# Moving the self-attention QKV and cross-attention query projections from fp32 to three-pass split fp16 matmuls

A Trainium2 kernel in raw Bass, reviewed for correctness before it was run.

## The reference

~~~python
import numpy as np
import jax
import jax.numpy as jnp
def _softmax(x, axis=-1):
    return jax.nn.softmax(x, axis=axis)
def _gelu(x):
    return jax.nn.gelu(x, approximate=True)
def _silu(x):
    return jax.nn.silu(x)
def _sigmoid(x):
    return jax.nn.sigmoid(x)
def _layernorm(x, axis=-1, eps=1e-05):
    m = jnp.mean(x, axis=axis, keepdims=True)
    v = jnp.var(x, axis=axis, keepdims=True)
    return (x - m) / jnp.sqrt(v + eps)
def _scatter_add(tgt, idx, src, axis=0):
    return tgt.at[idx].add(src)
def _segment_sum(src, seg, n):
    return jax.ops.segment_sum(src, seg, n)
kernel_name = 'mk_decoder_preln_d1_seqx_r4_4fdc66'
def setup_inputs(seed: int=0):
    np.random.seed(seed)
    _w = jnp.asarray
    def _rec_inputs():
        import jax
        import jax.numpy as jnp
        _rk = jax.random.key(seed)
        x = 7.22e-05 + 1 * jax.random.normal(jax.random.fold_in(_rk, 1), (16, 256, 256), jnp.float32)
        _lenS = 256 - jax.random.randint(jax.random.fold_in(_rk, 7), (16,), 0, max(1, 256 // 4) + 1, jnp.int32)
        _lenS2 = 77 - jax.random.randint(jax.random.fold_in(_rk, 8), (16,), 0, max(1, 77 // 4) + 1, jnp.int32)
        _ctx_1024P = jax.random.normal(jax.random.fold_in(_rk, 11), (16, 16, 256), jnp.float32)
        _ctx_1024c = jax.random.dirichlet(jax.random.fold_in(_rk, 511), 0.3 * jnp.ones((16,), jnp.float32), (16, 77))
        _ctx_1024t = jnp.einsum('bsk,bkd->bsd', _ctx_1024c, _ctx_1024P)
        _ctx_1024t = _ctx_1024t * jax.lax.rsqrt(jnp.mean(jnp.square(_ctx_1024t)) + 1e-12) * 0.953939
        ctx_1024 = 4.13588e-05 + 0.999923 * (_ctx_1024t + 0.3 * jax.random.normal(jax.random.fold_in(_rk, 611), (16, 77, 256), jnp.float32))
        return (x, ctx_1024)
    x, ctx_1024 = _rec_inputs()
    def _L0_attn_setup():
        import jax, jax.numpy as jnp
        import numpy as np
        EPS = 1e-06
        key = jax.random.key(seed)
        kx, kw = jax.random.split(key)
        B, L, D = (4, 2048, 256)
        x = jax.random.normal(kx, (B, L, D), dtype=jnp.float32)
        W = jax.random.normal(kw, (D, 3 * D), dtype=jnp.float32) * 0.02
        return {'x': x, 'W': W}
    _L0_attn_all = _L0_attn_setup()
    _L0_attn_in = {k: v for k, v in _L0_attn_all.items() if k in ('W',)}
    del _L0_attn_all
    def _L0_xattn_setup():
        import jax, jax.numpy as jnp
        import numpy as np
        B, LQ, LK = (4, 512, 512)
        DQ, DK, DO = (256, 256, 256)
        key = jax.random.key(seed)
        ks = jax.random.split(key, 9)
        s = 0.02
        return {'query_input': jax.random.normal(ks[0], (B, LQ, DQ), jnp.float32), 'key_input': jax.random.normal(ks[1], (B, LK, DK), jnp.float32), 'value_input': jax.random.normal(ks[2], (B, LK, DK), jnp.float32), 'Wq': jax.random.normal(ks[3], (DQ, DO), jnp.float32) * s, 'bq': jax.random.normal(ks[4], (DO,), jnp.float32) * s, 'Wk': jax.random.normal(ks[5], (DK, DO), jnp.float32) * s, 'bk': jax.random.normal(ks[6], (DO,), jnp.float32) * s, 'Wv': jax.random.normal(ks[7], (DK, DO), jnp.float32) * s, 'bv': jax.random.normal(ks[8], (DO,), jnp.float32) * s}
    _L0_xattn_all = _L0_xattn_setup()
    _L0_xattn_in = {k: v for k, v in _L0_xattn_all.items() if k in ('Wq', 'bq', 'Wk', 'bk', 'Wv', 'bv')}
    del _L0_xattn_all
    def _L0_ffn_setup():
        import jax, jax.numpy as jnp
        import numpy as np
        import math
        N_EMBD = 256
        HIDDEN = 4 * N_EMBD
        N_EXPERTS = 8
        TOP_K = 2
        B, T = (4, 512)
        def new_gelu(x):
            c = math.sqrt(2.0 / math.pi)
            return 0.5 * x * (1.0 + jnp.tanh(c * (x + 0.044715 * x * x * x)))
        def _moe_forward(x, Wfc_s, bfc_s, Wproj_s, bproj_s, Wr, Wfc, bfc, Wproj, bproj):
            Bb, Tt, C = x.shape
            xf = x.reshape(Bb * Tt, C)
            N = Bb * Tt
            shared = new_gelu(xf @ Wfc_s + bfc_s) @ Wproj_s + bproj_s
            logits = xf @ Wr
            probs = jax.nn.softmax(logits, axis=-1)
            topk_p, topk_i = jax.lax.top_k(probs, TOP_K)
            topk_p = topk_p / jnp.sum(topk_p, axis=-1, keepdims=True)
            gate = jnp.zeros((N, N_EXPERTS), dtype=xf.dtype)
            gate = gate.at[jnp.arange(N)[:, None], topk_i].add(topk_p)
            routed = jnp.zeros_like(xf)
            for e in range(N_EXPERTS):
                h = new_gelu(xf @ Wfc[e] + bfc[e]) @ Wproj[e] + bproj[e]
                routed = routed + h * gate[:, e:e + 1]
            return (shared + routed).reshape(Bb, Tt, C)
        key = jax.random.key(seed)
        ks = jax.random.split(key, 10)
        s = 0.02
        return {'x': jax.random.normal(ks[0], (B, T, N_EMBD), dtype=jnp.float32), 'Wfc_s': jax.random.normal(ks[1], (N_EMBD, HIDDEN), dtype=jnp.float32) * s, 'bfc_s': jnp.zeros((HIDDEN,), dtype=jnp.float32), 'Wproj_s': jax.random.normal(ks[2], (HIDDEN, N_EMBD), dtype=jnp.float32) * s, 'bproj_s': jnp.zeros((N_EMBD,), dtype=jnp.float32), 'Wr': jax.random.normal(ks[3], (N_EMBD, N_EXPERTS), dtype=jnp.float32) * s, 'Wfc': jax.random.normal(ks[4], (N_EXPERTS, N_EMBD, HIDDEN), dtype=jnp.float32) * s, 'bfc': jnp.zeros((N_EXPERTS, HIDDEN), dtype=jnp.float32), 'Wproj': jax.random.normal(ks[5], (N_EXPERTS, HIDDEN, N_EMBD), dtype=jnp.float32) * s, 'bproj': jnp.zeros((N_EXPERTS, N_EMBD), dtype=jnp.float32)}
    _L0_ffn_all = _L0_ffn_setup()
    _L0_ffn_in = {k: v for k, v in _L0_ffn_all.items() if k in ('Wfc_s', 'bfc_s', 'Wproj_s', 'bproj_s', 'Wr', 'Wfc', 'bfc', 'Wproj', 'bproj')}
    del _L0_ffn_all
    return {'x': x, 'ctx_1024': ctx_1024, 'L0_attn_W': _L0_attn_in['W'], 'L0_xattn_Wq': _L0_xattn_in['Wq'], 'L0_xattn_bq': _L0_xattn_in['bq'], 'L0_xattn_Wk': _L0_xattn_in['Wk'], 'L0_xattn_bk': _L0_xattn_in['bk'], 'L0_xattn_Wv': _L0_xattn_in['Wv'], 'L0_xattn_bv': _L0_xattn_in['bv'], 'L0_ffn_Wfc_s': _L0_ffn_in['Wfc_s'], 'L0_ffn_bfc_s': _L0_ffn_in['bfc_s'], 'L0_ffn_Wproj_s': _L0_ffn_in['Wproj_s'], 'L0_ffn_bproj_s': _L0_ffn_in['bproj_s'], 'L0_ffn_Wr': _L0_ffn_in['Wr'], 'L0_ffn_Wfc': _L0_ffn_in['Wfc'], 'L0_ffn_bfc': _L0_ffn_in['bfc'], 'L0_ffn_Wproj': _L0_ffn_in['Wproj'], 'L0_ffn_bproj': _L0_ffn_in['bproj']}
def reference(x, ctx_1024, L0_attn_W, L0_xattn_Wq, L0_xattn_bq, L0_xattn_Wk, L0_xattn_bk, L0_xattn_Wv, L0_xattn_bv, L0_ffn_Wfc_s, L0_ffn_bfc_s, L0_ffn_Wproj_s, L0_ffn_bproj_s, L0_ffn_Wr, L0_ffn_Wfc, L0_ffn_bfc, L0_ffn_Wproj, L0_ffn_bproj):
    import jax
    import jax.numpy as jnp
    def _L0_attn_ref(x, W):
        import jax, jax.numpy as jnp
        import numpy as np
        EPS = 1e-06
        D = x.shape[-1]
        qkv = x @ W
        q, k, v = jnp.split(qkv, 3, axis=-1)
        q = jax.nn.elu(q) + 1.0
        k = jax.nn.elu(k) + 1.0
        KV = jnp.einsum('bld,blh->bhd', k, v)
        k_sum = k.sum(axis=1)
        Z = 1.0 / (jnp.einsum('bld,bd->bl', q, k_sum) + EPS)
        V = jnp.einsum('bld,bhd,bl->blh', q, KV, Z)
        return V
    def _L0_xattn_ref(query_input, key_input, value_input, Wq, bq, Wk, bk, Wv, bv):
        import jax, jax.numpy as jnp
        import numpy as np
        B, LQ, LK = (4, 512, 512)
        DQ, DK, DO = (256, 256, 256)
        scale = jnp.asarray(DO, query_input.dtype) ** 0.5
        q = query_input @ Wq + bq
        k = key_input @ Wk + bk
        v = value_input @ Wv + bv
        attn = jnp.einsum('bqd,bkd->bqk', q, k) / scale
        attn = jax.nn.softmax(attn, axis=-1)
        return jnp.einsum('bqk,bkd->bqd', attn, v)
    def _L0_ffn_ref(x, Wfc_s, bfc_s, Wproj_s, bproj_s, Wr, Wfc, bfc, Wproj, bproj):
        import jax, jax.numpy as jnp
        import numpy as np
        import math
        N_EMBD = 256
        HIDDEN = 4 * N_EMBD
        N_EXPERTS = 8
        TOP_K = 2
        B, T = (4, 512)
        def new_gelu(x):
            c = math.sqrt(2.0 / math.pi)
            return 0.5 * x * (1.0 + jnp.tanh(c * (x + 0.044715 * x * x * x)))
        def _moe_forward(x, Wfc_s, bfc_s, Wproj_s, bproj_s, Wr, Wfc, bfc, Wproj, bproj):
            Bb, Tt, C = x.shape
            xf = x.reshape(Bb * Tt, C)
            N = Bb * Tt
            shared = new_gelu(xf @ Wfc_s + bfc_s) @ Wproj_s + bproj_s
            logits = xf @ Wr
            probs = jax.nn.softmax(logits, axis=-1)
            topk_p, topk_i = jax.lax.top_k(probs, TOP_K)
            topk_p = topk_p / jnp.sum(topk_p, axis=-1, keepdims=True)
            gate = jnp.zeros((N, N_EXPERTS), dtype=xf.dtype)
            gate = gate.at[jnp.arange(N)[:, None], topk_i].add(topk_p)
            routed = jnp.zeros_like(xf)
            for e in range(N_EXPERTS):
                h = new_gelu(xf @ Wfc[e] + bfc[e]) @ Wproj[e] + bproj[e]
                routed = routed + h * gate[:, e:e + 1]
            return (shared + routed).reshape(Bb, Tt, C)
        return _moe_forward(x, Wfc_s, bfc_s, Wproj_s, bproj_s, Wr, Wfc, bfc, Wproj, bproj)
    x = x + _L0_attn_ref(_layernorm(x, axis=-1), L0_attn_W)
    x = x + _L0_xattn_ref(_layernorm(x, axis=-1), ctx_1024, ctx_1024, L0_xattn_Wq, L0_xattn_bq, L0_xattn_Wk, L0_xattn_bk, L0_xattn_Wv, L0_xattn_bv)
    x = x + _L0_ffn_ref(_layernorm(x, axis=-1), L0_ffn_Wfc_s, L0_ffn_bfc_s, L0_ffn_Wproj_s, L0_ffn_bproj_s, L0_ffn_Wr, L0_ffn_Wfc, L0_ffn_bfc, L0_ffn_Wproj, L0_ffn_bproj)
    return x
_drawn_inputs = setup_inputs
def setup_inputs(seed=0):
    import zlib
    import numpy as np
    out = dict(_drawn_inputs(seed))
    spreads = {'L0_ffn_bfc_s': (0.0, 0.1),
     'L0_ffn_bproj_s': (0.0, 0.1),
     'L0_ffn_bfc': (0.0, 0.327),
     'L0_ffn_bproj': (0.0, 0.1)}
    factors = {'L0_xattn_Wq': 6.103, 'L0_xattn_bq': 8.0, 'L0_xattn_Wk': 6.236, 'L0_xattn_bk': 8.0}
    for name, (base, spread) in spreads.items():
        noise = np.random.default_rng([zlib.crc32(name.encode()), seed]).standard_normal(out[name].shape)
        drawn = base * np.exp(spread * noise) if base else spread * noise
        out[name] = jnp.asarray(drawn.astype(out[name].dtype))
    for name, factor in factors.items():
        out[name] = (out[name] * factor).astype(out[name].dtype)
    return out
~~~

## The kernel before

This version passed the check below.

Parts that the change does not touch are left out, as marked.

~~~python
from contextlib import ExitStack
import concourse.bass as bass
from concourse import mybir
F32 = mybir.dt.float32
F16 = mybir.dt.float16
I32 = mybir.dt.int32
U32 = mybir.dt.uint32
ALU = mybir.AluOpType
ACT = mybir.ActivationFunctionType
AX = mybir.AxisListType
ds = bass.ds
P = 128
LN_EPS = 1e-5
ATTN_EPS = 1e-6
W_SCALE = 256.0
A_SCALE = 16.0
UNSCALE = 1.0 / (W_SCALE * A_SCALE)
LAG = 4
def decoder_layer(nc, x, ctx_in, attn_w, wq_in, bq_in, wk_in, bk_in, wv_in, bv_in,
                  fc_s, bfc_s, proj_s, bproj_s, wr_in, fc, bfc, proj, bproj, out):
    B, S, D = x.shape
    CK = ctx_in.shape[1]
    E, _, H = fc.shape
    T = B * S
    TB = S // P
    TILES = T // P
    DK = D // P
    FC = H // P
    BLK = S
    NSH = T // BLK
    NRT = 2 * T // BLK + E - 1
    NBLK = NSH + NRT
    ROW = D + E + 1
    HALVES = 2 * (E + 1)
    SCALE = float(D) ** -0.5
    PADS = 3
    PAD_STEPS = NRT // PADS
    assert NRT % PADS == 0 and PAD_STEPS == B - 3
    assert S == 256 and D == 256 and H == 1024 and CK <= P
    rows_dram = nc.dram_tensor("rows_by_expert", [NRT * BLK, ROW], F32).ap()
    x2_dram = nc.dram_tensor("x2_residual", [T, D], F32).ap()
# ... lines 42 to 45 left out
    with ExitStack() as stack:
        def sb(name, shape, dt):
            return stack.enter_context(nc.sbuf_tensor(name, shape, dt))
        def pb(name, shape, dt=F32):
            return stack.enter_context(nc.psum_tensor(name, shape, dt))
        def sem(name):
            return stack.enter_context(nc.semaphore(name))
# ... lines 53 to 86 left out
        FW = ROW * TB + 512 + 1024 + 512 + 1024 + 512 + 256
        fbuf = sb("expert_buffers", [P, FW], F32)
        at = [0]
        def cut(n):
            at[0] += n
            return fbuf[:, at[0] - n:at[0]]
        xrow = cut(ROW * TB).rearrange("p (t w) -> p t w", t=TB)
        x2blk = cut(512).rearrange("p (t n) -> p t n", t=TB)
        xT = [cut(512).bitcast(F16).rearrange("p (k l n) -> p k l n", k=DK, l=2) for _ in range(2)]
        g32 = [cut(256) for _ in range(2)]
        gs = [cut(256).bitcast(F16).rearrange("p (l n) -> p l n", l=2) for _ in range(4)]
        ybuf = cut(512).rearrange("p (t n) -> p t n", t=TB)
        b2blk = cut(256)
# ... lines 100 to 103 left out
        tail2 = w2[:, last:last + 4 * 2048].bitcast(F32)
        regions = [[tail1, 0, 4096], [tail2, 0, 4096], [fbuf, 0, FW]]
        def lend(n, pattern=None, **dims):
            for r in regions:
                if r[2] - r[1] >= n:
                    r[1] += n
                    ap = r[0][:, r[1] - n:r[1]]
                    return ap.rearrange(pattern, **dims) if pattern else ap
            raise ValueError("no room")
        wqkv = lend(DK * 3 * D, "p (k n) -> p k n", k=DK)
        wq = lend(DK * D, "p (k n) -> p k n", k=DK)
        wk = lend(DK * D, "p (k n) -> p k n", k=DK)
        wv = lend(DK * D, "p (k n) -> p k n", k=DK)
        xn = [lend(TB * D, "p (t n) -> p t n", t=TB) for _ in range(3)]
        xnT = [lend(DK * S, "p (k n) -> p k n", k=DK) for _ in range(3)]
        expk = lend(TB * D, "p (t n) -> p t n", t=TB)
        expq = lend(DK * S, "p (k n) -> p k n", k=DK)
        kfeat = lend(TB * D, "p (t n) -> p t n", t=TB)
        qfeatT = lend(DK * S, "p (k n) -> p k n", k=DK)
        q2T = lend(DK * S, "p (k n) -> p k n", k=DK)
        vones = lend(TB * (D + 1), "p (t n) -> p t n", t=TB)
        state = lend(DK * (D + 1), "p (k n) -> p k n", k=DK)
        ctx_sb = lend(D)
        ctxT = lend(DK * CK, "p (k n) -> p k n", k=DK)
        k2T = lend(DK * CK, "p (k n) -> p k n", k=DK)
        v2 = lend(D)
        bv = lend(D)
        prob = lend(TB * CK, "p (t n) -> p t n", t=TB)
        probT = lend(S)
        wr = lend(DK * E, "p (k n) -> p k n", k=DK)
        pad_row = lend(ROW)
        bias_rows = lend(P)
        route = [[tail2, 0, 4096]]
        def scratch(n):
            route[0][1] += n
            return tail2[:, route[0][1] - n:route[0][1]]
        TE = TILES * E
        def te(ap):
            return ap.rearrange("p (t e) -> p t e", e=E)
        hot = [te(scratch(TE)) for _ in range(2)]
        gated = te(scratch(TE))
        picked = scratch(TE).bitcast(F16)[:, 0:TE]
        iota_te = te(scratch(TE))
        iota_i = scratch(TE).bitcast(I32)
# ... lines 148 to 169 left out
        bank0 = pb("bank0", [P, 512])
        bank_kv = pb("bank_kv", [P, 2, 512])
        bank3 = pb("bank3", [P, 512])
        bank_st = pb("bank_st", [P, 2, 512])
        bank6 = pb("bank6", [P, 512])
        bank7 = pb("bank7", [P, 512])
        tr = bank0[:, :].rearrange("p (k n) -> p k n", k=DK)
        qps = bank3[:, :].rearrange("p (k n) -> p k n", k=DK)
        q2ps = bank6[:, :].rearrange("p (k n) -> p k n", k=DK)
        ctxT_ps = bank7[:, 0:DK * CK].rearrange("p (k n) -> p k n", k=DK)
        k2T_ps = bank7[:, 256:256 + DK * CK].rearrange("p (k n) -> p k n", k=DK)
        v2_ps = bank7[:, 0:D]
        sc_ps = bank7[:, 0:TB * CK].rearrange("p (t n) -> p t n", t=TB)
        pT_ps = bank7[:, 0:S]
        pv_ps = bank_kv[:, 0, :].rearrange("p (t n) -> p t n", t=TB)
        lg_ps = bank_kv[:, 1, 0:TB * E].rearrange("p (t n) -> p t n", t=TB)
        count_ps = bank6[:, :].rearrange("p (j n) -> p j n", j=2)
        hid = [bank0, bank3]
        ypair = [bank_kv, bank_st]
        rowT_ps = bank7[:, :].bitcast(F16)
        s = {}
        for name in ("wqkv_loaded const_loaded x_loaded ctx_loaded w1_loaded w2_loaded x2_stored pads_stored "
                     "ident16_set ones_set ident_set pow_set biasT_done bias_ready "
                     "sums_step stats_step var_ready rstd_ready xn1_ready xn2_ready xn3_ready "
                     "t1_done t2_done t3_done t1_copied t2_copied t3_copied "
                     "kv_done q_done expk_ready v_copied expq_ready reluk_ready reluq_ready kfeat_ready qfeat_ready "
                     "state_done state_copied attn_done z_step x1_ready "
                     "ctxT_done ctxT_copied k2v2_done k2_ready v2_ready q2_done q2_ready "
                     "scores_done smax_step smax_ready p_ready rinv_ready pT_done pT_copied pv_done x2_ready "
                     "logits_done logits_copied max_step top_step top_ready hi_step xf_ready w_hi w_lo "
                     "route_step route_iota last_hi last_lo exp_gate counts_done picked_ready routed rows_sent "
                     "up_done gelu_done g_hi g_ready down_done y_read y_ready rowT_done xT_ready "
                     "meta_taken carried xrow_loaded x2blk_loaded b2_loaded y_stored y_added").split():
            s[name] = sem(name)
        block = stack.enter_context(nc.Block())
        def live(b):
            return not isinstance(b, int) or 0 <= b < B
        def got(eng, name, b):
            eng.wait_ge(s[name], b + 1)
        def got_if(eng, name, b):
            if isinstance(b, int):
                b = min(b, B - 1)
                if b < 0:
                    return
            eng.wait_ge(s[name], b + 1)
        def apart(eng):
            eng.wait_ge(s["ones_set"], 1)
        def steps(eng, step, first, end):
            for i in range(-2, first):
                step(i)
            with eng.Fori(first, end) as i:
                step(i)
            for i in range(end, B + LAG + 1):
# ... lines 223 to 227 left out
        def part_count(i):
            if isinstance(i, int) and not LAG <= i < B:
                return min(max(i, 0), 2)
            return i - (LAG - 2)
        def stream(eng, body):
            body(0, 0, False, None)
# ... lines 234 to 245 left out
        def is_last(G):
            return isinstance(G, int) and G == NBLK - 1
        def next_kind(G, routed):
            if is_last(G):
                return None
            return "routed" if routed or (isinstance(G, int) and G == NSH - 1) else "shared"
        @block.sync
        def _(sp):
            def load(dst, src):
                sp.dma_start(dst, src).then_inc(s["const_loaded"], 16)
            sp.dma_start(rows[:, 0:TB, 0:D], tiles_of(x_rows, 0)).then_inc(s["x_loaded"], 16)
            sp.dma_start(wqkv, attn_w.rearrange("(k p) n -> p k n", p=P)).then_inc(s["wqkv_loaded"], 16)
            load(wq, wq_in.rearrange("(k p) n -> p k n", p=P))
            load(wk, wk_in.rearrange("(k p) n -> p k n", p=P))
            load(wv, wv_in.rearrange("(k p) n -> p k n", p=P))
            load(wr, wr_in.rearrange("(k p) n -> p k n", p=P))
            load(bias_rows[0:E * FC, :], bfc.rearrange("e (c p) -> (e c) p", p=P))
            load(bias_rows[E * FC:NB1, :], bfc_s.rearrange("(c p) -> c p", p=P))
            load(bias_rows[NB1:NB1 + DK, :], bq_in.rearrange("(k p) -> k p", p=P))
            load(bias_rows[NB1 + DK:NB1 + 2 * DK, :], bk_in.rearrange("(k p) -> k p", p=P))
            load(bv, bv_in.rearrange("(a n) -> a n", a=1).broadcast_to([P, D]))
            w1_half = fc.rearrange("e (k p) f -> (e k) p f", p=P)
            w2_half = proj.rearrange("e (h c p) n -> (e h) p c n", p=P, c=4)
            w1_shared = fc_s.rearrange("(k p) f -> k p f", p=P)
            w2_shared = proj_s.rearrange("(h c p) n -> h p c n", p=P, c=4)
            def load_half(half, before, split="w_lo"):
                shared = isinstance(half, int) and half >= 2 * E
                a = w1_shared[half - 2 * E] if shared else w1_half[ds(half, 1)].rearrange("a p f -> p (a f)")
                c = w2_shared[half - 2 * E] if shared else w2_half[ds(half, 1)].rearrange("a p c n -> p (a c) n")
                sp.wait_ge(s[split], before)
                sp.dma_start(stage1[:, :], a).then_inc(s["w1_loaded"], 16)
                sp.dma_start(stage2[:, :, :], c).then_inc(s["w2_loaded"], 16)
            def step(i):
                if (half := half_of(i)) is not None:
                    load_half(half, part_count(i))
                if not isinstance(i, int) or 1 <= i <= PAD_STEPS:
                    n = i - 1
                    sp.dma_start(rows_dram.rearrange("(n q p) w -> n p q w", p=P, q=PADS * TB)[ds(n, 1)]
                                 .rearrange("n p q w -> p (n q) w"),
                                 pad_row.rearrange("p (q w) -> p q w", q=1).broadcast_to([P, PADS * TB, ROW]))\
                        .then_inc(s["pads_stored"], 16)
                b = i + 3
                if (isinstance(b, int) and 1 <= b < B) or not isinstance(b, int):
                    sp.wait_ge(s["x_loaded"], b * 16)
                    sp.dma_start(rows[:, ds(b * TB, TB), 0:D], tiles_of(x_rows, b)).then_inc(s["x_loaded"], 16)
                if live(i - 1):
                    b = i - 1
                    sp.wait_ge(s["ctxT_done"], b)
                    sp.dma_start(ctx_sb[0:CK, :], ctx_in[ds(b, 1)].rearrange("b s d -> s (b d)"))\
                        .then_inc(s["ctx_loaded"], 16)
                if live(i - 3):
                    b = i - 3
                    got(sp, "x2_ready", b)
                    sp.wait_ge(s["x2_stored"], b * 16)
                    sp.dma_start(tiles_of(x2_dram, b), rows[:, ds(b * TB, TB), 0:D])\
                        .then_inc(s["x2_stored"], 16)
            sp.wait_ge(s["pow_set"], 4)
            steps(sp, step, LAG, B - 3)
            sp.wait_ge(s["logits_done"], B)
            sp.wait_ge(s["pads_stored"], PAD_STEPS * 16)
            def load_b2(G, e):
                sp.wait_ge(s["y_read"], G)
# ... lines 308 to 312 left out
            def shared_block(G):
                if isinstance(G, int) and G == 0:
                    sp.wait_ge(s["x2_stored"], B * 16)
                else:
                    sp.wait_ge(s["y_ready"], G)
# ... lines 318 to 351 left out
        def _(pool):
# ... lines 353 to 381 left out
            pool.wait_ge(s["routed"], 1)
            pool.wait_ge(s["pads_stored"], PAD_STEPS * 16)
            for t in range(TILES):
                for j in range(2):
# ... lines 386 to 388 left out
            for q in range(4):
                half = 2 * E - 4 + q
                parts = ((w1, stage1[:, :]), (w2, stage2[:, :, :].rearrange("p c n -> p (c n)")))
                pool.wait_ge(s["w1_loaded"], (HALVES - 3 + q) * 16)
                pool.wait_ge(s["w2_loaded"], (HALVES - 3 + q) * 16)
                for w, stage in parts:
                    op = pool.tensor_scalar(stage, stage, W_SCALE, None, ALU.mult)
# ... lines 396 to 426 left out
        def _(act):
            def copy(dst, src, name):
                act.activation(dst, src, ACT.Copy).then_inc(s[name], 1)
            def convert_hi(half, before):
                act.wait_ge(s["w1_loaded"], (before + 1) * 16)
                act.wait_ge(s["w2_loaded"], (before + 1) * 16)
                act.activation(w1[:, ds(half * 2048, 1024)], stage1[:, :], ACT.Copy, scale=W_SCALE)
                act.activation(w2[:, ds(half * 2048, 1024)], stage2[:, :, :].rearrange("p c n -> p (c n)"),
                               ACT.Copy, scale=W_SCALE).then_inc(s["w_hi"], 1)
            def step(i):
                if live(i):
                    got(act, "t1_done", i)
                    copy(xnT[0], tr, "t1_copied")
                if live(i - 1):
                    got(act, "state_done", i - 1)
                    copy(state, bank_st[:, :, 0:D + 1], "state_copied")
                if live(i - 3):
                    b = i - 3
                    got(act, "smax_ready", b)
                    got_if(act, "pT_done", b - 1)
                    for t in range(TB):
                        op = act.activation(prob[:, t, :], sc_ps[:, t, :], ACT.Exp, bias=nbias[:, t:t + 1],
                                            scale=SCALE, accum_out=psum_p[:, t:t + 1])
                    op.then_inc(s["p_ready"], 1)
                if (half := half_of(i)) is not None:
                    convert_hi(half, part_count(i))
                if live(i):
                    got(act, "kv_done", i)
                    got_if(act, "kfeat_ready", i - 1)
                    act.activation(expk, bank_kv[:, :, 0:D], ACT.Exp).then_inc(s["expk_ready"], 1)
                    got_if(act, "state_done", i - 1)
                    act.activation(kfeat, bank_kv[:, :, 0:D], ACT.Relu).then_inc(s["reluk_ready"], 1)
                    copy(vones[:, :, 0:D], bank_kv[:, :, D:2 * D], "v_copied")
                    got(act, "q_done", i)
                    got_if(act, "qfeat_ready", i - 1)
                    act.activation(expq, qps, ACT.Exp).then_inc(s["expq_ready"], 1)
                if live(i - 3):
                    got(act, "pT_done", i - 3)
                    got_if(act, "pv_done", i - 4)
                    copy(probT[0:CK, :], pT_ps[0:CK, :], "pT_copied")
                if live(i - 2):
                    got(act, "t2_done", i - 2)
                    copy(xnT[1], tr, "t2_copied")
                if live(i):
                    got_if(act, "attn_done", i - 1)
                    act.activation(qfeatT, qps, ACT.Relu).then_inc(s["reluq_ready"], 1)
                if live(i - 2):
                    got(act, "ctxT_done", i - 2)
                    copy(ctxT, ctxT_ps, "ctxT_copied")
                if live(i - 4):
                    got(act, "t3_done", i - 4)
                    copy(xnT[2], tr, "t3_copied")
                if isinstance(i, int) and i == 0:
                    act.wait_ge(s["biasT_done"], 1)
                    copy(bias_cols[:, :], bank6[:, 0:NB1 + 2 * DK], "bias_ready")
                    act.wait_ge(s["bias_ready"], 1)
                if live(i - 2):
                    got(act, "k2v2_done", i - 2)
                    for m in range(DK):
                        op = act.activation(k2T[:, m, :], k2T_ps[:, m, :], ACT.Identity, bias=bk[:, m:m + 1])
                    op.then_inc(s["k2_ready"], 1)
                    got(act, "q2_done", i - 2)
                    for m in range(DK):
                        op = act.activation(q2T[:, m, :], q2ps[:, m, :], ACT.Identity, bias=bq[:, m:m + 1])
                    op.then_inc(s["q2_ready"], 1)
            steps(act, step, LAG + 1, B)
            act.wait_ge(s["route_step"], 1)
            act.activation(edlog, dlog, ACT.Exp).then_inc(s["exp_gate"], 1)
            def body(G, parity, routed, before):
                e = E
                if routed:
                    e = act.value_load(blk_expert[0:1, ds(G - NSH, 1)], min_val=0, max_val=E - 1)
                for f in range(FC):
                    got(act, "up_done", FC * G + f)
                    if not (isinstance(G, int) and FC * G + f < 2):
                        act.wait_ge(s["g_ready"], FC * G + (f - 1))
                    bias = bias_cols[:, ds(e * FC + f, 1)]
                    act.activation(g32[f % 2], hid[f % 2][:, 0:BLK], ACT.Gelu_apprx_tanh, bias=bias,
                                   scale=UNSCALE).then_inc(s["gelu_done"], 1)
                    if f == 5 and not is_last(G):
                        got(act, "rowT_done", G + 1)
                        copy(xT[1 - parity].rearrange("p k l n -> p (k l n)"), rowT_ps, "xT_ready")
            act.wait_ge(s["logits_done"], B)
            got(act, "rowT_done", 0)
            copy(xT[0].rearrange("p k l n -> p (k l n)"), rowT_ps, "xT_ready")
            stream(act, body)
        @block.vector
        def _(dve):
# ... lines 515 to 520 left out
            def convert_lo(half, before):
                dve.wait_ge(s["w_hi"], before + 1)
                for w, stage in ((w1, stage1[:, :]), (w2, stage2[:, :, :].rearrange("p c n -> p (c n)"))):
                    op = dve.scalar_tensor_tensor(w[:, ds(half * 2048 + 1024, 1024)], stage, W_SCALE,
                                                  w[:, ds(half * 2048, 1024)], ALU.mult, ALU.subtract)
                op.then_inc(s["w_lo"], 1)
            def layer_norm(n, b):
                got_if(dve, f"t{n + 1}_done", b - 1)
                if n == 2:
                    got_if(dve, "xf_ready", b - 1)
                for t in range(TB):
                    r = rows[:, ds(b * TB + t, 1), 0:D].rearrange("p a n -> p (a n)")
                    op = dve.tensor_scalar(xn[n][:, t, :], r, mv[:, n, t, 0:1],
                                           rstd[:, n * TB + t:n * TB + t + 1], ALU.subtract, ALU.mult)
                op.then_inc(s[f"xn{n + 1}_ready"], 1)
            def step(i):
                if live(i - 5):
                    got(dve, "logits_done", i - 5)
                    dve.tensor_copy(lg[:, :, :], lg_ps).then_inc(s["logits_copied"], 1)
                if live(i + 1) or live(i - 2) or live(i - 4):
                    dve.wait_ge(s["rstd_ready"], i + 2)
                for n, b in ((1, i - 2), (2, i - 4), (0, i + 1)):
                    if live(b):
                        layer_norm(n, b)
                if live(i - 3):
                    b = i - 3
                    got(dve, "scores_done", b)
                    got_if(dve, "p_ready", b - 1)
                    chain(dve.reduce_max(nmax[:, :], sc_ps, AX.X, negate=True), "smax_step", b + 1)
                    dve.tensor_scalar(nbias[:, :], nmax[:, :], SCALE, None, ALU.mult).then_inc(s["smax_ready"], 1)
                if live(i - 4):
                    b = i - 4
                    dve.wait_ge(s["x2_stored"], (b + 1) * 16)
                    got(dve, "xn3_ready", b)
                    hi = rows16[:, ds(b * TB, TB), 0:D]
                    lo = rows16[:, ds(b * TB, TB), D:2 * D]
                    chain(dve.tensor_scalar(hi, xn[2], A_SCALE, None, ALU.mult), "hi_step", b + 1)
                    dve.scalar_tensor_tensor(lo, xn[2], A_SCALE, hi, ALU.mult, ALU.subtract).then_inc(s["xf_ready"], 1)
                if live(i - 5):
                    b = i - 5
# ... lines 561 to 566 left out
                        op = dve.max_index(max8_at[:, t, :], max8[:, t, :], lg[:, t, :])
                    chain(op, "top_step", b + 1)
                    dve.tensor_copy(top[:, ds(b * TB, TB), :], max8[:, :, 0:2])
                    dve.tensor_copy(top_f[:, ds(b * TB, TB), :], max8_at[:, :, 0:2]).then_inc(s["top_ready"], 1)
                if (half := half_of(i)) is not None:
                    convert_lo(half, part_count(i))
                if live(i):
                    got(dve, "reluk_ready", i)
                    dve.scalar_tensor_tensor(kfeat, expk, 1.0, kfeat, ALU.min, ALU.add).then_inc(s["kfeat_ready"], 1)
                if live(i - 3):
                    got(dve, "p_ready", i - 3)
                    dve.reciprocal(rinv[:, :], psum_p[:, :]).then_inc(s["rinv_ready"], 1)
                if live(i - 1):
                    b = i - 1
                    got(dve, "attn_done", b)
                    chain(dve.tensor_scalar(zden[:, :], bank_st[:, :, D], ATTN_EPS, None, ALU.add),
                          "z_step", 2 * b + 1)
                    chain(dve.reciprocal(zinv[:, :], zden[:, :]), "z_step", 2 * b + 2)
                    for t in range(TB):
                        r = rows[:, ds(b * TB + t, 1), 0:D].rearrange("p a n -> p (a n)")
                        op = dve.scalar_tensor_tensor(r, bank_st[:, t, 0:D], zinv[:, t:t + 1], r, ALU.mult, ALU.add)
                    op.then_inc(s["x1_ready"], 1)
                if live(i):
                    got(dve, "reluq_ready", i)
                    dve.scalar_tensor_tensor(qfeatT, expq, 1.0, qfeatT, ALU.min, ALU.add).then_inc(s["qfeat_ready"], 1)
                if live(i - 3):
                    b = i - 3
                    got(dve, "rinv_ready", b)
                    got(dve, "pv_done", b)
                    for t in range(TB):
                        r = rows[:, ds(b * TB + t, 1), 0:D].rearrange("p a n -> p (a n)")
                        op = dve.scalar_tensor_tensor(r, pv_ps[:, t, :], rinv[:, t:t + 1], r, ALU.mult, ALU.add)
                    op.then_inc(s["x2_ready"], 1)
                norms = [(n, b) for n, b in ((0, i + 2), (1, i - 1), (2, i - 3)) if live(b)]
                if norms:
                    for n, b in norms:
                        apart(dve)
                        if n == 0:
                            dve.wait_ge(s["x_loaded"], (b + 1) * 16)
                        else:
                            got(dve, "x1_ready" if n == 1 else "x2_ready", b)
# ... lines 608 to 709 left out
            def body(G, parity, routed, before):
                for f in range(FC):
# ... lines 712 to 716 left out
                    chain(dve.tensor_scalar(g[:, 0, :], g32[f % 2], A_SCALE, None, ALU.mult), "g_hi", c + 1)
                    dve.scalar_tensor_tensor(g[:, 1, :], g32[f % 2], A_SCALE, g[:, 0, :], ALU.mult, ALU.subtract)\
                        .then_inc(s["g_ready"], 1)
                    if isinstance(G, int) and G < 2:
                        route(FC * G + f)
                    if f == 2 and not (isinstance(G, int) and G == 0):
                        evacuate(G - 1, 1 - parity, shared=before == "shared")
                    if f == 6 and next_kind(G, routed) == "routed":
                        n = G + (1 - NSH)
                        expert = dve.value_load(blk_expert[0:1, ds(n, 1)], min_val=0, max_val=E - 1)
                        got(dve, "rowT_done", G + 1)
                        if not (isinstance(n, int) and n < 2):
                            dve.wait_ge(s["y_added"], (n - 1) * (16 * TB))
                        dve.tensor_copy(gate[1 - parity][:, :],
# ... lines 731 to 736 left out
        @block.tensor
        def _(pe):
            def tile(t):
                return slice(t * P, (t + 1) * P)
            def transpose_norm(n):
                for t in range(TB):
                    for k in range(DK):
                        op = pe.transpose(tr[:, k, tile(t)], xn[n][:, t, tile(k)], ident[:, :])
                return op
            def step(i):
                if live(i):
                    got(pe, "xn1_ready", i)
                    got_if(pe, "t3_copied", i - 5)
                    transpose_norm(0).then_inc(s["t1_done"], 1)
                if live(i - 1):
                    b = i - 1
                    got(pe, "kfeat_ready", b)
                    got(pe, "v_copied", b)
                    got_if(pe, "x1_ready", b - 1)
                    for m in range(DK):
                        for t in range(TB):
                            op = pe.matmul(bank_st[:, m, 0:D + 1], kfeat[:, t, tile(m)], vones[:, t, :],
                                           start=t == 0, stop=t == TB - 1)
                    op.then_inc(s["state_done"], 1)
                if live(i - 3):
                    b = i - 3
                    got(pe, "q2_ready", b)
                    got(pe, "v2_ready", b)
                    for t in range(TB):
                        for m in range(DK):
                            op = pe.matmul(sc_ps[:, t, :], q2T[:, m, tile(t)], k2T[:, m, :], start=m == 0, stop=m == DK - 1)
                    op.then_inc(s["scores_done"], 1)
                if live(i):
                    if isinstance(i, int) and i == 0:
                        pe.wait_ge(s["wqkv_loaded"], 16)
                    got(pe, "t1_copied", i)
                    got_if(pe, "x2_ready", i - 4)
                    got_if(pe, "logits_copied", i - 5)
                    for t in range(TB):
                        for k in range(DK):
                            op = pe.matmul(bank_kv[:, t, :], xnT[0][:, k, tile(t)], wqkv[:, k, D:3 * D],
                                           start=k == 0, stop=k == DK - 1)
                    op.then_inc(s["kv_done"], 1)
                    got_if(pe, "reluq_ready", i - 1)
                    for m in range(DK):
                        for k in range(DK):
                            op = pe.matmul(qps[:, m, :], wqkv[:, k, tile(m)], xnT[0][:, k, :],
                                           start=k == 0, stop=k == DK - 1)
                    op.then_inc(s["q_done"], 1)
                if isinstance(i, int) and i == 0:
                    pe.wait_ge(s["const_loaded"], 9 * 16)
                    n = NB1 + 2 * DK
                    pe.transpose(bank6[:, 0:n], bias_rows[0:n, :], ident[0:n, 0:n]).then_inc(s["biasT_done"], 1)
                if live(i - 3):
                    got(pe, "p_ready", i - 3)
                    for t in range(TB):
                        op = pe.transpose(pT_ps[0:CK, tile(t)], prob[:, t, :], ident[:, :])
                    op.then_inc(s["pT_done"], 1)
                if live(i - 2):
                    got(pe, "xn2_ready", i - 2)
                    got_if(pe, "t1_copied", i)
                    transpose_norm(1).then_inc(s["t2_done"], 1)
                if live(i - 1):
                    b = i - 1
                    got(pe, "state_copied", b)
                    got(pe, "qfeat_ready", b)
                    for t in range(TB):
                        for m in range(DK):
                            op = pe.matmul(bank_st[:, t, 0:D + 1], qfeatT[:, m, tile(t)], state[:, m, :],
                                           start=m == 0, stop=m == DK - 1)
                    op.then_inc(s["attn_done"], 1)
                if live(i - 2):
                    b = i - 2
                    pe.wait_ge(s["ctx_loaded"], (b + 1) * 16)
                    got_if(pe, "pT_copied", b - 1)
                    for k in range(DK):
                        op = pe.transpose(ctxT_ps[:, k, :], ctx_sb[0:CK, tile(k)], ident[0:CK, 0:CK])
                    op.then_inc(s["ctxT_done"], 1)
                if live(i - 3):
                    b = i - 3
                    got(pe, "pT_copied", b)
                    got_if(pe, "v_copied", i)
                    for t in range(TB):
                        op = pe.matmul(pv_ps[:, t, :], probT[0:CK, tile(t)], v2[0:CK, :], start=True, stop=True)
                    op.then_inc(s["pv_done"], 1)
                if live(i - 4):
                    got(pe, "xn3_ready", i - 4)
                    got_if(pe, "t2_copied", i - 2)
                    transpose_norm(2).then_inc(s["t3_done"], 1)
                if live(i - 2):
                    b = i - 2
                    got(pe, "ctxT_copied", b)
                    for m in range(DK):
                        for k in range(DK):
                            pe.matmul(k2T_ps[:, m, :], wk[:, k, tile(m)], ctxT[:, k, :], start=k == 0, stop=k == DK - 1)
                    for k in range(DK):
                        op = pe.matmul(v2_ps[0:CK, :], ctxT[:, k, :], wv[:, k, :], start=k == 0, stop=k == DK - 1)
                    op.then_inc(s["k2v2_done"], 1)
                    got(pe, "t2_copied", b)
                    if isinstance(b, int) and b == 0:
                        pe.wait_ge(s["bias_ready"], 1)
                    got_if(pe, "q2_ready", b - 1)
                    for m in range(DK):
                        for k in range(DK):
                            op = pe.matmul(q2ps[:, m, :], wq[:, k, tile(m)], xnT[1][:, k, :], start=k == 0, stop=k == DK - 1)
                    op.then_inc(s["q2_done"], 1)
                if live(i - 4):
                    got(pe, "t3_copied", i - 4)
                    got_if(pe, "v_copied", i)
                    for t in range(TB):
                        for k in range(DK):
                            op = pe.matmul(lg_ps[:, t, :], xnT[2][:, k, tile(t)], wr[:, k, :], start=k == 0, stop=k == DK - 1)
                    op.then_inc(s["logits_done"], 1)
            pe.wait_ge(s["ident_set"], 1)
# ... lines 851 to 858 left out
            def shared_source(G):
                def source(t, part, k):
                    at = part * D + k * P
                    return rows16[:, ds(G * TB + t, 1), at:at + P].rearrange("p a n -> p (a n)")
                return source
            xrow16 = xrow.bitcast(F16)
            def routed_source(t, part, k):
                at = part * D + k * P
                return xrow16[:, t, at:at + P]
            def up(G, parity, e, f):
                c = FC * G + f
# ... lines 870 to 926 left out
            pe.wait_ge(s["xf_ready"], B)
            pe.wait_ge(s["pads_stored"], PAD_STEPS * 16)
            pe.wait_ge(s["ident_set"], 2)
            pe.wait_ge(s["ident16_set"], 1)
# ... lines 931 to 938 left out
_INS = ['x', 'ctx_1024', 'L0_attn_W', 'L0_xattn_Wq', 'L0_xattn_bq', 'L0_xattn_Wk', 'L0_xattn_bk', 'L0_xattn_Wv',
        'L0_xattn_bv', 'L0_ffn_Wfc_s', 'L0_ffn_bfc_s', 'L0_ffn_Wproj_s', 'L0_ffn_bproj_s', 'L0_ffn_Wr',
        'L0_ffn_Wfc', 'L0_ffn_bfc', 'L0_ffn_Wproj', 'L0_ffn_bproj']
def kernel(**inputs):
# ... lines 943 to 947 left out
    for name in _INS:
        a = np.ascontiguousarray(inputs[name])
        arrays["in_" + name] = a
        args.append(nc.dram_tensor("in_" + name, a.shape, mybir.dt.from_np(a.dtype), kind="ExternalInput").ap())
    out = nc.dram_tensor("out", inputs["x"].shape, F32, kind="ExternalOutput").ap()
# ... lines 953 to 956 left out
~~~

## The change

The change replaces the fp32 matmuls of the QKV projection and of the cross-attention query projection with three fp16 passes (hi·hi, hi·lo, lo·hi), using the scales that the FFN already uses. The weights are loaded once into the idle FFN staging buffers. ScalarE converts them to their high halves and VectorE to their low halves, into `proj16`. Each transposed layer-norm block of the first two norms is split the same way: ScalarE writes the high part and VectorE the remainder, read from the same PSUM bank, and the later activations undo the scale with `UNSCALE`.

~~~diff
--- before.py
+++ after.py
@@ -109,14 +109,14 @@
                     r[1] += n
                     ap = r[0][:, r[1] - n:r[1]]
                     return ap.rearrange(pattern, **dims) if pattern else ap
             raise ValueError("no room")
-        wqkv = lend(DK * 3 * D, "p (k n) -> p k n", k=DK)
-        wq = lend(DK * D, "p (k n) -> p k n", k=DK)
+        proj16 = lend(DK * 4 * D).bitcast(F16).rearrange("p (k l n) -> p k l n", k=DK, l=2)
         wk = lend(DK * D, "p (k n) -> p k n", k=DK)
         wv = lend(DK * D, "p (k n) -> p k n", k=DK)
         xn = [lend(TB * D, "p (t n) -> p t n", t=TB) for _ in range(3)]
-        xnT = [lend(DK * S, "p (k n) -> p k n", k=DK) for _ in range(3)]
+        xnT = [lend(DK * S).bitcast(F16).rearrange("p (k l n) -> p k l n", k=DK, l=2) for _ in range(2)]
+        xnT.append(lend(DK * S, "p (k n) -> p k n", k=DK))
         expk = lend(TB * D, "p (t n) -> p t n", t=TB)
         expq = lend(DK * S, "p (k n) -> p k n", k=DK)
         kfeat = lend(TB * D, "p (t n) -> p t n", t=TB)
         qfeatT = lend(DK * S, "p (k n) -> p k n", k=DK)
@@ -132,8 +132,9 @@
         probT = lend(S)
         wr = lend(DK * E, "p (k n) -> p k n", k=DK)
         pad_row = lend(ROW)
         bias_rows = lend(P)
+        proj_stage = [stage1[:, :], stage2[:, :, :].rearrange("p c n -> p (c n)")]
         route = [[tail2, 0, 4096]]
         def scratch(n):
             route[0][1] += n
             return tail2[:, route[0][1] - n:route[0][1]]
@@ -187,12 +188,12 @@
         hid = [bank0, bank3]
         ypair = [bank_kv, bank_st]
         rowT_ps = bank7[:, :].bitcast(F16)
         s = {}
-        for name in ("wqkv_loaded const_loaded x_loaded ctx_loaded w1_loaded w2_loaded x2_stored pads_stored "
+        for name in ("proj_loaded proj_hi proj_lo const_loaded x_loaded ctx_loaded w1_loaded w2_loaded x2_stored pads_stored "
                      "ident16_set ones_set ident_set pow_set biasT_done bias_ready "
                      "sums_step stats_step var_ready rstd_ready xn1_ready xn2_ready xn3_ready "
-                     "t1_done t2_done t3_done t1_copied t2_copied t3_copied "
+                     "t1_done t2_done t3_done t1_copied t2_copied t1_split t2_split t3_copied "
                      "kv_done q_done expk_ready v_copied expq_ready reluk_ready reluq_ready kfeat_ready qfeat_ready "
                      "state_done state_copied attn_done z_step x1_ready "
                      "ctxT_done ctxT_copied k2v2_done k2_ready v2_ready q2_done q2_ready "
                      "scores_done smax_step smax_ready p_ready rinv_ready pT_done pT_copied pv_done x2_ready "
@@ -253,10 +254,12 @@
         def _(sp):
             def load(dst, src):
                 sp.dma_start(dst, src).then_inc(s["const_loaded"], 16)
             sp.dma_start(rows[:, 0:TB, 0:D], tiles_of(x_rows, 0)).then_inc(s["x_loaded"], 16)
-            sp.dma_start(wqkv, attn_w.rearrange("(k p) n -> p k n", p=P)).then_inc(s["wqkv_loaded"], 16)
-            load(wq, wq_in.rearrange("(k p) n -> p k n", p=P))
+            for k in range(DK):
+                rows_k = slice(k * P, (k + 1) * P)
+                sp.dma_start(proj_stage[k][:, 0:3 * D], attn_w[rows_k, :]).then_inc(s["proj_loaded"], 16)
+                sp.dma_start(proj_stage[k][:, 3 * D:4 * D], wq_in[rows_k, :]).then_inc(s["proj_loaded"], 16)
             load(wk, wk_in.rearrange("(k p) n -> p k n", p=P))
             load(wv, wv_in.rearrange("(k p) n -> p k n", p=P))
             load(wr, wr_in.rearrange("(k p) n -> p k n", p=P))
             load(bias_rows[0:E * FC, :], bfc.rearrange("e (c p) -> (e c) p", p=P))
@@ -275,8 +278,10 @@
                 sp.wait_ge(s[split], before)
                 sp.dma_start(stage1[:, :], a).then_inc(s["w1_loaded"], 16)
                 sp.dma_start(stage2[:, :, :], c).then_inc(s["w2_loaded"], 16)
             def step(i):
+                if isinstance(i, int) and i == 0:
+                    sp.wait_ge(s["proj_lo"], 1)
                 if (half := half_of(i)) is not None:
                     load_half(half, part_count(i))
                 if not isinstance(i, int) or 1 <= i <= PAD_STEPS:
                     n = i - 1
@@ -435,9 +440,9 @@
                                ACT.Copy, scale=W_SCALE).then_inc(s["w_hi"], 1)
             def step(i):
                 if live(i):
                     got(act, "t1_done", i)
-                    copy(xnT[0], tr, "t1_copied")
+                    act.activation(xnT[0][:, :, 0, :], tr, ACT.Copy, scale=A_SCALE).then_inc(s["t1_copied"], 1)
                 if live(i - 1):
                     got(act, "state_done", i - 1)
                     copy(state, bank_st[:, :, 0:D + 1], "state_copied")
                 if live(i - 3):
@@ -452,25 +457,26 @@
                     convert_hi(half, part_count(i))
                 if live(i):
                     got(act, "kv_done", i)
                     got_if(act, "kfeat_ready", i - 1)
-                    act.activation(expk, bank_kv[:, :, 0:D], ACT.Exp).then_inc(s["expk_ready"], 1)
+                    act.activation(expk, bank_kv[:, :, 0:D], ACT.Exp, scale=UNSCALE).then_inc(s["expk_ready"], 1)
                     got_if(act, "state_done", i - 1)
-                    act.activation(kfeat, bank_kv[:, :, 0:D], ACT.Relu).then_inc(s["reluk_ready"], 1)
-                    copy(vones[:, :, 0:D], bank_kv[:, :, D:2 * D], "v_copied")
+                    act.activation(kfeat, bank_kv[:, :, 0:D], ACT.Relu, scale=UNSCALE).then_inc(s["reluk_ready"], 1)
+                    act.activation(vones[:, :, 0:D], bank_kv[:, :, D:2 * D], ACT.Copy, scale=UNSCALE)\
+                        .then_inc(s["v_copied"], 1)
                     got(act, "q_done", i)
                     got_if(act, "qfeat_ready", i - 1)
-                    act.activation(expq, qps, ACT.Exp).then_inc(s["expq_ready"], 1)
+                    act.activation(expq, qps, ACT.Exp, scale=UNSCALE).then_inc(s["expq_ready"], 1)
                 if live(i - 3):
                     got(act, "pT_done", i - 3)
                     got_if(act, "pv_done", i - 4)
                     copy(probT[0:CK, :], pT_ps[0:CK, :], "pT_copied")
                 if live(i - 2):
                     got(act, "t2_done", i - 2)
-                    copy(xnT[1], tr, "t2_copied")
+                    act.activation(xnT[1][:, :, 0, :], tr, ACT.Copy, scale=A_SCALE).then_inc(s["t2_copied"], 1)
                 if live(i):
                     got_if(act, "attn_done", i - 1)
-                    act.activation(qfeatT, qps, ACT.Relu).then_inc(s["reluq_ready"], 1)
+                    act.activation(qfeatT, qps, ACT.Relu, scale=UNSCALE).then_inc(s["reluq_ready"], 1)
                 if live(i - 2):
                     got(act, "ctxT_done", i - 2)
                     copy(ctxT, ctxT_ps, "ctxT_copied")
                 if live(i - 4):
@@ -486,10 +492,15 @@
                         op = act.activation(k2T[:, m, :], k2T_ps[:, m, :], ACT.Identity, bias=bk[:, m:m + 1])
                     op.then_inc(s["k2_ready"], 1)
                     got(act, "q2_done", i - 2)
                     for m in range(DK):
-                        op = act.activation(q2T[:, m, :], q2ps[:, m, :], ACT.Identity, bias=bq[:, m:m + 1])
+                        op = act.activation(q2T[:, m, :], q2ps[:, m, :], ACT.Identity, bias=bq[:, m:m + 1],
+                                            scale=UNSCALE)
                     op.then_inc(s["q2_ready"], 1)
+            act.wait_ge(s["proj_loaded"], 2 * DK * 16)
+            for k in range(DK):
+                op = act.activation(proj16[:, k, 0, :], proj_stage[k], ACT.Copy, scale=W_SCALE)
+            op.then_inc(s["proj_hi"], 1)
             steps(act, step, LAG + 1, B)
             act.wait_ge(s["route_step"], 1)
             act.activation(edlog, dlog, ACT.Exp).then_inc(s["exp_gate"], 1)
             def body(G, parity, routed, before):
@@ -532,8 +543,11 @@
                     r = rows[:, ds(b * TB + t, 1), 0:D].rearrange("p a n -> p (a n)")
                     op = dve.tensor_scalar(xn[n][:, t, :], r, mv[:, n, t, 0:1],
                                            rstd[:, n * TB + t:n * TB + t + 1], ALU.subtract, ALU.mult)
                 op.then_inc(s[f"xn{n + 1}_ready"], 1)
+            def split_lo(n):
+                dve.scalar_tensor_tensor(xnT[n][:, :, 1, :], tr, A_SCALE, xnT[n][:, :, 0, :], ALU.mult, ALU.subtract)\
+                    .then_inc(s[f"t{n + 1}_split"], 1)
             def step(i):
                 if live(i - 5):
                     got(dve, "logits_done", i - 5)
                     dve.tensor_copy(lg[:, :, :], lg_ps).then_inc(s["logits_copied"], 1)
@@ -541,8 +555,17 @@
                     dve.wait_ge(s["rstd_ready"], i + 2)
                 for n, b in ((1, i - 2), (2, i - 4), (0, i + 1)):
                     if live(b):
                         layer_norm(n, b)
+                if isinstance(i, int) and i == -1:
+                    dve.wait_ge(s["proj_hi"], 1)
+                    for k in range(DK):
+                        op = dve.scalar_tensor_tensor(proj16[:, k, 1, :], proj_stage[k], W_SCALE, proj16[:, k, 0, :],
+                                                      ALU.mult, ALU.subtract)
+                    op.then_inc(s["proj_lo"], 1)
+                if live(i):
+                    got(dve, "t1_copied", i)
+                    split_lo(0)
                 if live(i - 3):
                     b = i - 3
                     got(dve, "scores_done", b)
                     got_if(dve, "p_ready", b - 1)
@@ -572,8 +595,11 @@
                     convert_lo(half, part_count(i))
                 if live(i):
                     got(dve, "reluk_ready", i)
                     dve.scalar_tensor_tensor(kfeat, expk, 1.0, kfeat, ALU.min, ALU.add).then_inc(s["kfeat_ready"], 1)
+                if live(i - 2):
+                    got(dve, "t2_copied", i - 2)
+                    split_lo(1)
                 if live(i - 3):
                     got(dve, "p_ready", i - 3)
                     dve.reciprocal(rinv[:, :], psum_p[:, :]).then_inc(s["rinv_ready"], 1)
                 if live(i - 1):
@@ -742,8 +768,16 @@
                 for t in range(TB):
                     for k in range(DK):
                         op = pe.transpose(tr[:, k, tile(t)], xn[n][:, t, tile(k)], ident[:, :])
                 return op
+            PASSES = ((0, 0), (0, 1), (1, 0))
+            def project_q(dst, first, x):
+                for m in range(DK):
+                    for k in range(DK):
+                        for a, c in PASSES:
+                            op = pe.matmul(dst[:, m, :], proj16[:, k, c, first + m * P:first + (m + 1) * P],
+                                           x[:, k, a, :], start=(k, a, c) == (0, 0, 0), stop=(k, a, c) == (DK - 1, 1, 0))
+                return op
             def step(i):
                 if live(i):
                     got(pe, "xn1_ready", i)
                     got_if(pe, "t3_copied", i - 5)
@@ -767,25 +801,23 @@
                             op = pe.matmul(sc_ps[:, t, :], q2T[:, m, tile(t)], k2T[:, m, :], start=m == 0, stop=m == DK - 1)
                     op.then_inc(s["scores_done"], 1)
                 if live(i):
                     if isinstance(i, int) and i == 0:
-                        pe.wait_ge(s["wqkv_loaded"], 16)
-                    got(pe, "t1_copied", i)
+                        pe.wait_ge(s["proj_lo"], 1)
+                    got(pe, "t1_split", i)
                     got_if(pe, "x2_ready", i - 4)
                     got_if(pe, "logits_copied", i - 5)
                     for t in range(TB):
                         for k in range(DK):
-                            op = pe.matmul(bank_kv[:, t, :], xnT[0][:, k, tile(t)], wqkv[:, k, D:3 * D],
-                                           start=k == 0, stop=k == DK - 1)
+                            for a, c in PASSES:
+                                op = pe.matmul(bank_kv[:, t, :], xnT[0][:, k, a, tile(t)], proj16[:, k, c, D:3 * D],
+                                               start=(k, a, c) == (0, 0, 0), stop=(k, a, c) == (DK - 1, 1, 0))
                     op.then_inc(s["kv_done"], 1)
                     got_if(pe, "reluq_ready", i - 1)
-                    for m in range(DK):
-                        for k in range(DK):
-                            op = pe.matmul(qps[:, m, :], wqkv[:, k, tile(m)], xnT[0][:, k, :],
-                                           start=k == 0, stop=k == DK - 1)
+                    op = project_q(qps, 0, xnT[0])
                     op.then_inc(s["q_done"], 1)
                 if isinstance(i, int) and i == 0:
-                    pe.wait_ge(s["const_loaded"], 9 * 16)
+                    pe.wait_ge(s["const_loaded"], 8 * 16)
                     n = NB1 + 2 * DK
                     pe.transpose(bank6[:, 0:n], bias_rows[0:n, :], ident[0:n, 0:n]).then_inc(s["biasT_done"], 1)
                 if live(i - 3):
                     got(pe, "p_ready", i - 3)
@@ -793,9 +825,9 @@
                         op = pe.transpose(pT_ps[0:CK, tile(t)], prob[:, t, :], ident[:, :])
                     op.then_inc(s["pT_done"], 1)
                 if live(i - 2):
                     got(pe, "xn2_ready", i - 2)
-                    got_if(pe, "t1_copied", i)
+                    got_if(pe, "t1_split", i)
                     transpose_norm(1).then_inc(s["t2_done"], 1)
                 if live(i - 1):
                     b = i - 1
                     got(pe, "state_copied", b)
@@ -820,9 +852,9 @@
                         op = pe.matmul(pv_ps[:, t, :], probT[0:CK, tile(t)], v2[0:CK, :], start=True, stop=True)
                     op.then_inc(s["pv_done"], 1)
                 if live(i - 4):
                     got(pe, "xn3_ready", i - 4)
-                    got_if(pe, "t2_copied", i - 2)
+                    got_if(pe, "t2_split", i - 2)
                     transpose_norm(2).then_inc(s["t3_done"], 1)
                 if live(i - 2):
                     b = i - 2
                     got(pe, "ctxT_copied", b)
@@ -831,15 +863,13 @@
                             pe.matmul(k2T_ps[:, m, :], wk[:, k, tile(m)], ctxT[:, k, :], start=k == 0, stop=k == DK - 1)
                     for k in range(DK):
                         op = pe.matmul(v2_ps[0:CK, :], ctxT[:, k, :], wv[:, k, :], start=k == 0, stop=k == DK - 1)
                     op.then_inc(s["k2v2_done"], 1)
-                    got(pe, "t2_copied", b)
+                    got(pe, "t2_split", b)
                     if isinstance(b, int) and b == 0:
                         pe.wait_ge(s["bias_ready"], 1)
                     got_if(pe, "q2_ready", b - 1)
-                    for m in range(DK):
-                        for k in range(DK):
-                            op = pe.matmul(q2ps[:, m, :], wq[:, k, tile(m)], xnT[1][:, k, :], start=k == 0, stop=k == DK - 1)
+                    op = project_q(q2ps, 3 * D, xnT[1])
                     op.then_inc(s["q2_done"], 1)
                 if live(i - 4):
                     got(pe, "t3_copied", i - 4)
                     got_if(pe, "v_copied", i)
~~~

## The check

The check is the build for the chip, then a run in the instruction-level simulator with its race detector on. The run must end, and the outputs must be finite and agree with the reference within bounds. The ways it can end:

A. it passes
B. a data race: two accesses to the same memory (SBUF, PSUM or DRAM) that nothing orders, a PSUM bank conflict among them
C. a semaphore race: a wait that different increments can meet, or an increment or clear that is not ordered with a wait and can change what the wait sees
D. deadlock or hang: instructions wait on each other for ever, whether the build finds the cycle, the simulator stops, or the run times out
E. NaN or inf turns up in an output or on the way
F. wrong values: finite, but they differ from the reference by more than the check allows
G. a read of memory that was never written or still holds another tile's data, or an access out of bounds
H. the build refuses the kernel: no space, an operand or instruction that the hardware rules do not allow, or a check of the builder such as low-precision accumulation
I. the chip stops the program with an error

## The review, before the run

**Room and layout.** `proj16` takes 2·4·256 = 2048 fp32 words, exactly the old `wqkv` (1536) plus `wq` (512). The first-fit `lend` therefore puts every later buffer where it was. Each split `xnT` is still 512 words, or 1024 fp16 as (2, 2, 256). `xnT[2]` stays fp32 for the logits. Column offsets agree: q at 0, k and v at `D:3 * D`, wq at `3 * D`.

**Staging buffers.** Four DMAs raise `proj_loaded` to 64, and ScalarE waits for `2 * DK * 16` = 64. VectorE waits for `proj_hi`. The first FFN load into `stage1` and `stage2` waits for `proj_lo` at SP step 0. `proj_lo` rides on VectorE's last conversion, so both readers are finished. PE also waits for `proj_lo` before the first projection. `w1_loaded` counts do not move, because the new loads have their own semaphore.

**const_loaded.** One load is gone: wk, wv, wr, four bias loads and bv make 8, and the PE wait is now `8 * 16`.

**bank0 (`tr`), the place that deserves the least trust.** It now has two readers per block.
- ScalarE copies, then VectorE's `split_lo` waits for `t1_copied` or `t2_copied`, so the two never read the bank together.
- t2 overwrites t1 only after `got_if(pe, "t1_split", i)`.
- t3 overwrites t2 only after `t2_split`.
- The next t1 waits only for `t3_copied` of i-5, which is no wait at all for i < 5. At i = 3 the previous occupant is t2 of block 0, but PE already passed `got(pe, "t2_split", b)` in step 2. At i = 1 and 2 it passed `t1_split` in the step before.
- In the tail steps `got_if` clamps to block 15, and both split semaphores reach 16.

**xnT reuse.** ScalarE rewrites the high part after `t1_done` of the next block. That transpose follows the previous q matmuls in PE order, and PE had waited for `t1_split` before them. VectorE rewrites the low part after `t1_copied`, so it inherits the same order. `xnT[1]` is protected likewise by `t2_done`. The late routing scratch overlays these buffers. PE takes every split wait before its q2 matmul, so anything ordered after PE's last use is ordered after VectorE too.

**Deadlock.** VectorE in step i now waits early for `t1_copied`(i). That needs PE's first item of step i and the end of ScalarE step i-1, and both depend only on VectorE steps up to i-1. `split_lo(1)` comes after `kfeat`. It needs ScalarE through the t2 copy, so pT, q, t2 and `p_ready`. These need `smax_ready`, `xn2_ready` and `t1_split`, all issued earlier in the same VectorE step. At start-up, step -1 needs only x blocks, `rstd_ready` and `proj_hi`; SP step 0 is not among them. No cycle.

**Accumulation.** Start falls on (0,0,0) and stop on (1,1,0), once per group. The two m groups in one bank run one after the other, so the second start's clearing of the written bits across the whole bank (the Trainium skill, "PSUM — Partial Sum Buffer") does no harm.

**Operands.** `split_lo` has one PSUM input and one SBUF input, and its fp16 output goes to SBUF. The fp32-to-fp16 forms match `convert_hi` and `convert_lo`.

**Numerics.** PSUM holds 4096 times the value. Exp, Relu, the v copy and the q2 Identity all take `scale=UNSCALE`. The q2 bias is added after the scale, since ACTIVATE computes func(scale·in + bias) (the Trainium skill, "ScalarE: Activation LUTs"). The low part is scaled value minus high, so its sign fits a plain sum. The dropped lo·lo term is near 2^-22 relative. Scaled inputs stay near 100, far from the fp16 maximum. A flipped top-2 choice from a 1e-6 error is unlikely over 4096 tokens.

**Remaining doubt.** Omitted lines could still name `wqkv_loaded` or wait for nine constant loads, or define the stages after `proj_stage`. Nothing shown suggests it.

Chances: A 87%, B 4%, C 1%, D 2%, E 1%, F 2%, G 1%, H 2%, I 0%.

Forecast: A

## The result

The version passed the check.

## Which parts matter

Each of these was run through the same check:

- the change without its part at lines 439 to 492 (from `copy(xnT[0], tr, "t1_copied")`) of the kernel before: was refused by the build ("AssertionError: activation free size mismatch: AP[0] has 1024 elements per partition, AP[1] has 512 elements per partition /   line 497, in _: steps(act, step, LAG + 1, B) /   line 220, in steps: step(i)")

## Why

The version passed, so the orderings below held in the simulator with its race detector on. Only one run with a part left out is shown. It covers the shape tie on ScalarE; the other slips named here were not run.

**One PSUM bank, two readers.** Each norm's transpose in `tr` (`bank0`) was read by ScalarE alone. For the first two norms VectorE now reads it as well.
- `got(dve, "t1_copied", i)` and `got(dve, "t2_copied", i - 2)` put VectorE's read after ScalarE's.
- PE writes t2 over t1 only after `got_if(pe, "t1_split", i)`, and t3 over t2 only after `got_if(pe, "t2_split", i - 2)`.
- The first transpose of a step has no new wait and needs none. In steps 1 and 2 the previous occupant is t1 of the step before, and PE took `t1_split` before its kv matmuls. In steps 3 and 4 it is t2 of block 0 and block 1, and PE took `got(pe, "t2_split", b)` before the q2 matmuls.
- From step 5 the previous occupant is t3, which only ScalarE reads and which `t3_copied` still covers.

Keeping `t1_copied` in both of PE's t1 waits would, by the code, have left t2 free to overwrite the bank under VectorE, in step 2 at least. It would also have let the (1, 0) pass read a low half not yet written.

**Borrowed staging.** `stage1` and `stage2` first hold projection weights. Four DMAs of 16 meet `2 * DK * 16` = 64, ScalarE raises `proj_hi`, and VectorE raises `proj_lo` after its last read. The old guard, `sp.wait_ge(s[split], before)`, is met at once when `before` is 0. The new `sp.wait_ge(s["proj_lo"], 1)` at SP step 0 is what keeps an FFN load at that step off the weights.

**No cycle at start-up.** The conversion sits in VectorE step -1, while ScalarE converts before its steps begin. The x loads for blocks 1 and 2 are issued in SP steps -2 and -1, ahead of SP's wait.

**Counts.** wk, wv, wr, four bias loads and bv make eight, so `8 * 16` can be met. With `9 * 16` left in place, PE would have waited for ever.

**Shapes.** `xnT[0]` and `xnT[1]` keep their bytes but hold 1024 fp16 elements per partition, twice the 512 fp32 elements of `tr`. With the ScalarE part left out, `copy(xnT[0], tr, "t1_copied")` was refused: "AP[0] has 1024 elements per partition, AP[1] has 512 elements per partition". ScalarE must fill only `[:, :, 0, :]`.

**Accumulation and scale.** Each group of six matmuls starts at (0, 0, 0) and stops at (1, 1, 0). Groups sharing a bank run one after another. Sums are 256 · 16 = 4096 times too large, and each of the six activations that read them carries `scale=UNSCALE`. A missing one on Exp would have pushed most exponentials far out of range. The low half is scaled value minus high half, so the three passes add; of the four products only low times low is dropped, and each low half is itself rounded to fp16.

**What is not settled.** The size of the numerical margin and the need for each single wait are not shown. The left-out lines, among them the definitions of `half_of` and `stage1`, rest on the pass alone.

## On a chip

On a chip, two engines touching one bank and quadrant at once raise an error rather than stall, as the Trainium skill states on its page "PSUM — Partial Sum Buffer"; by the code, the `t1_copied` and `t1_split` chain, and its t2 twin, keep ScalarE, VectorE and PE apart in `bank0` while it holds the first two norms. Whether the three fp16 passes are faster than the fp32 matmuls, and whether the chip rounds the split exactly as the simulator does, rests on nothing shown.

## The review in hindsight

The forecast of A was right. The deciding step was following `tr` through all three engines and noticing that the next t1 "waits only for `t3_copied` of i-5, which is no wait at all for i < 5", then finding the missing order in waits that PE had already taken before its matmuls. That turned a wait that looks absent into one that is implied.

The count there is short by one trip. It works out steps 1, 2 and 3 and leaves out step 4, where the previous occupant is t2 of block 1. The same `got(pe, "t2_split", b)`, taken in step 3, closes it, so the conclusion stands.

The counts of 64 for `proj_loaded` and 8 for `const_loaded`, and the observation that `proj_lo` rides on the last conversion, were other places where a slip could have raced or hung. The review worked both counts out in numbers.

## What to carry to other kernels

When a buffer gains a second reader, check that every wait that guarded its reuse now covers both readers: the later reader's semaphore can stand for both where that reader itself waits for the first. For trips where a wait falls away, find the earlier wait that implies it, or add one. When idle staging is borrowed for a one-time load, check that the first ordinary load is held back, since a guard that waits for zero holds nothing. When a buffer is viewed in a narrower dtype, its element count grows: the left-out part here was refused because a full-buffer copy no longer matched its source.
